# First raw-engine version of the fused DLRM tower: embedding gather, pairwise dot products and three-layer MLP with hand-written semaphores

A Trainium2 kernel in raw Bass, reviewed for correctness before it was run.

## The reference

~~~python
import numpy as np
import jax
import jax.numpy as jnp
def _softmax(x, axis=-1):
    return jax.nn.softmax(x, axis=axis)
def _gelu(x):
    return jax.nn.gelu(x, approximate=True)
def _silu(x):
    return jax.nn.silu(x)
def _sigmoid(x):
    return jax.nn.sigmoid(x)
def _layernorm(x, axis=-1, eps=1e-05):
    m = jnp.mean(x, axis=axis, keepdims=True)
    v = jnp.var(x, axis=axis, keepdims=True)
    return (x - m) / jnp.sqrt(v + eps)
def _scatter_add(tgt, idx, src, axis=0):
    return tgt.at[idx].add(src)
def _segment_sum(src, seg, n):
    return jax.ops.segment_sum(src, seg, n)
kernel_name = 'mk_dlrm_tower_d1_rec_r8_dc2d2c'
def setup_inputs(seed: int=0):
    np.random.seed(seed)
    _w = jnp.asarray
    def _rec_inputs():
        import jax
        import jax.numpy as jnp
        _tk = jax.random.key(seed)
        ids = jnp.stack([jax.random.randint(jax.random.fold_in(_tk, 200 + f), (512,), 0, v, jnp.int32) for f, v in enumerate([1250, 125000, 1250, 1250, 1000, 1250, 1250, 1000, 1000, 1250, 1250, 1000, 1000, 12500, 1250, 1000, 1250, 1250, 1250, 12500, 1000, 1000, 1000, 12500, 1250, 1000])], axis=1)
        tbl_0 = 0.05 * jax.random.normal(jax.random.fold_in(_tk, 500 + 0), (1250, 128), jnp.float32)
        tbl_1 = 0.05 * jax.random.normal(jax.random.fold_in(_tk, 500 + 1), (125000, 128), jnp.float32)
        tbl_2 = 0.05 * jax.random.normal(jax.random.fold_in(_tk, 500 + 2), (1250, 128), jnp.float32)
        tbl_3 = 0.05 * jax.random.normal(jax.random.fold_in(_tk, 500 + 3), (1250, 128), jnp.float32)
        tbl_4 = 0.05 * jax.random.normal(jax.random.fold_in(_tk, 500 + 4), (1000, 128), jnp.float32)
        tbl_5 = 0.05 * jax.random.normal(jax.random.fold_in(_tk, 500 + 5), (1250, 128), jnp.float32)
        tbl_6 = 0.05 * jax.random.normal(jax.random.fold_in(_tk, 500 + 6), (1250, 128), jnp.float32)
        tbl_7 = 0.05 * jax.random.normal(jax.random.fold_in(_tk, 500 + 7), (1000, 128), jnp.float32)
        tbl_8 = 0.05 * jax.random.normal(jax.random.fold_in(_tk, 500 + 8), (1000, 128), jnp.float32)
        tbl_9 = 0.05 * jax.random.normal(jax.random.fold_in(_tk, 500 + 9), (1250, 128), jnp.float32)
        tbl_10 = 0.05 * jax.random.normal(jax.random.fold_in(_tk, 500 + 10), (1250, 128), jnp.float32)
        tbl_11 = 0.05 * jax.random.normal(jax.random.fold_in(_tk, 500 + 11), (1000, 128), jnp.float32)
        tbl_12 = 0.05 * jax.random.normal(jax.random.fold_in(_tk, 500 + 12), (1000, 128), jnp.float32)
        tbl_13 = 0.05 * jax.random.normal(jax.random.fold_in(_tk, 500 + 13), (12500, 128), jnp.float32)
        tbl_14 = 0.05 * jax.random.normal(jax.random.fold_in(_tk, 500 + 14), (1250, 128), jnp.float32)
        tbl_15 = 0.05 * jax.random.normal(jax.random.fold_in(_tk, 500 + 15), (1000, 128), jnp.float32)
        tbl_16 = 0.05 * jax.random.normal(jax.random.fold_in(_tk, 500 + 16), (1250, 128), jnp.float32)
        tbl_17 = 0.05 * jax.random.normal(jax.random.fold_in(_tk, 500 + 17), (1250, 128), jnp.float32)
        tbl_18 = 0.05 * jax.random.normal(jax.random.fold_in(_tk, 500 + 18), (1250, 128), jnp.float32)
        tbl_19 = 0.05 * jax.random.normal(jax.random.fold_in(_tk, 500 + 19), (12500, 128), jnp.float32)
        tbl_20 = 0.05 * jax.random.normal(jax.random.fold_in(_tk, 500 + 20), (1000, 128), jnp.float32)
        tbl_21 = 0.05 * jax.random.normal(jax.random.fold_in(_tk, 500 + 21), (1000, 128), jnp.float32)
        tbl_22 = 0.05 * jax.random.normal(jax.random.fold_in(_tk, 500 + 22), (1000, 128), jnp.float32)
        tbl_23 = 0.05 * jax.random.normal(jax.random.fold_in(_tk, 500 + 23), (12500, 128), jnp.float32)
        tbl_24 = 0.05 * jax.random.normal(jax.random.fold_in(_tk, 500 + 24), (1250, 128), jnp.float32)
        tbl_25 = 0.05 * jax.random.normal(jax.random.fold_in(_tk, 500 + 25), (1000, 128), jnp.float32)
        _rk = jax.random.fold_in(_tk, 7)
        r_dense = -0.000520686 + 1.00062 * jax.random.normal(jax.random.fold_in(_rk, 101), (512, 128), jnp.float32)
        W_top1 = 0.0456912 * jax.random.normal(jax.random.fold_in(_tk, 801), (479, 512), jnp.float32)
        W_top2 = 0.0441942 * jax.random.normal(jax.random.fold_in(_tk, 802), (512, 256), jnp.float32)
        W_top3 = 0.0625 * jax.random.normal(jax.random.fold_in(_tk, 803), (256, 1), jnp.float32)
        b_top1 = jnp.zeros((512,), jnp.float32)
        b_top2 = jnp.zeros((256,), jnp.float32)
        return (r_dense, ids, tbl_0, tbl_1, tbl_2, tbl_3, tbl_4, tbl_5, tbl_6, tbl_7, tbl_8, tbl_9, tbl_10, tbl_11, tbl_12, tbl_13, tbl_14, tbl_15, tbl_16, tbl_17, tbl_18, tbl_19, tbl_20, tbl_21, tbl_22, tbl_23, tbl_24, tbl_25, W_top1, b_top1, W_top2, b_top2, W_top3)
    r_dense, ids, tbl_0, tbl_1, tbl_2, tbl_3, tbl_4, tbl_5, tbl_6, tbl_7, tbl_8, tbl_9, tbl_10, tbl_11, tbl_12, tbl_13, tbl_14, tbl_15, tbl_16, tbl_17, tbl_18, tbl_19, tbl_20, tbl_21, tbl_22, tbl_23, tbl_24, tbl_25, W_top1, b_top1, W_top2, b_top2, W_top3 = _rec_inputs()
    def _L0_rec_setup():
        import jax, jax.numpy as jnp
        import numpy as np
        B, NUM_EMBS, D = (2048, 26, 128)
        key = jax.random.key(seed)
        k1, k2 = jax.random.split(key)
        dense = jax.random.normal(k1, (B, D), dtype=jnp.float32)
        embs = jax.random.normal(k2, (B, NUM_EMBS, D), dtype=jnp.float32)
        return {'dense': dense, 'embs': embs}
    _L0_rec_all = _L0_rec_setup()
    _L0_rec_in = {k: v for k, v in _L0_rec_all.items() if k in ()}
    del _L0_rec_all
    return {'r_dense': r_dense, 'ids': ids, 'tbl_0': tbl_0, 'tbl_1': tbl_1, 'tbl_2': tbl_2, 'tbl_3': tbl_3, 'tbl_4': tbl_4, 'tbl_5': tbl_5, 'tbl_6': tbl_6, 'tbl_7': tbl_7, 'tbl_8': tbl_8, 'tbl_9': tbl_9, 'tbl_10': tbl_10, 'tbl_11': tbl_11, 'tbl_12': tbl_12, 'tbl_13': tbl_13, 'tbl_14': tbl_14, 'tbl_15': tbl_15, 'tbl_16': tbl_16, 'tbl_17': tbl_17, 'tbl_18': tbl_18, 'tbl_19': tbl_19, 'tbl_20': tbl_20, 'tbl_21': tbl_21, 'tbl_22': tbl_22, 'tbl_23': tbl_23, 'tbl_24': tbl_24, 'tbl_25': tbl_25, 'W_top1': W_top1, 'b_top1': b_top1, 'W_top2': W_top2, 'b_top2': b_top2, 'W_top3': W_top3}
def reference(r_dense, ids, tbl_0, tbl_1, tbl_2, tbl_3, tbl_4, tbl_5, tbl_6, tbl_7, tbl_8, tbl_9, tbl_10, tbl_11, tbl_12, tbl_13, tbl_14, tbl_15, tbl_16, tbl_17, tbl_18, tbl_19, tbl_20, tbl_21, tbl_22, tbl_23, tbl_24, tbl_25, W_top1, b_top1, W_top2, b_top2, W_top3):
    import jax
    import jax.numpy as jnp
    def _L0_rec_ref(dense, embs):
        import jax, jax.numpy as jnp
        import numpy as np
        B, NUM_EMBS, D = (2048, 26, 128)
        T = jnp.concatenate([dense[:, None, :], embs], axis=1)
        N = T.shape[1]
        Z = jnp.einsum('bnd,bmd->bnm', T, T)
        iu0, iu1 = jnp.triu_indices(N, k=1)
        return Z[:, iu0, iu1]
    e = jnp.stack([tbl_0[ids[:, 0]], tbl_1[ids[:, 1]], tbl_2[ids[:, 2]], tbl_3[ids[:, 3]], tbl_4[ids[:, 4]], tbl_5[ids[:, 5]], tbl_6[ids[:, 6]], tbl_7[ids[:, 7]], tbl_8[ids[:, 8]], tbl_9[ids[:, 9]], tbl_10[ids[:, 10]], tbl_11[ids[:, 11]], tbl_12[ids[:, 12]], tbl_13[ids[:, 13]], tbl_14[ids[:, 14]], tbl_15[ids[:, 15]], tbl_16[ids[:, 16]], tbl_17[ids[:, 17]], tbl_18[ids[:, 18]], tbl_19[ids[:, 19]], tbl_20[ids[:, 20]], tbl_21[ids[:, 21]], tbl_22[ids[:, 22]], tbl_23[ids[:, 23]], tbl_24[ids[:, 24]], tbl_25[ids[:, 25]]], axis=1)
    z = _L0_rec_ref(r_dense, e)
    z = z.reshape(z.shape[0], -1)
    h = jnp.concatenate([z, r_dense], axis=1)
    h = jnp.maximum(h @ W_top1 + b_top1, 0.0)
    h = jnp.maximum(h @ W_top2 + b_top2, 0.0)
    y = h @ W_top3
    return y
_drawn_inputs = setup_inputs
def setup_inputs(seed=0):
    import zlib
    import numpy as np
    out = dict(_drawn_inputs(seed))
    spreads = {'b_top1': (0.0, 0.1), 'b_top2': (0.0, 0.1)}
    factors = {}
    for name, (base, spread) in spreads.items():
        noise = np.random.default_rng([zlib.crc32(name.encode()), seed]).standard_normal(out[name].shape)
        drawn = base * np.exp(spread * noise) if base else spread * noise
        out[name] = jnp.asarray(drawn.astype(out[name].dtype))
    for name, factor in factors.items():
        out[name] = (out[name] * factor).astype(out[name].dtype)
    return out
~~~

## The kernel

A first version; none has passed the check yet.

The kernel gathers 26 embedding rows per sample with indirect DMAs and transposes them on the TensorEngine. It computes all pairwise dot products of four samples per matmul, then spreads the diagonal blocks into a layout on which the first MLP layer is a plain accumulation. Batches of 128 samples run in hardware loops on each engine, with VectorE and ScalarE sharing the PSUM evacuations. The last batch is split into two 64-sample passes to shorten the tail. Hand-placed semaphores order everything, and gathers for the next batch overlap compute on the current one.

~~~python
from contextlib import ExitStack
import concourse.bass as bass
from concourse import mybir
VOCABS = [1250, 125000, 1250, 1250, 1000, 1250, 1250, 1000, 1000, 1250, 1250, 1000, 1000, 12500, 1250, 1000,
          1250, 1250, 1250, 12500, 1000, 1000, 1000, 12500, 1250, 1000]
P = 128
B = 512
F = len(VOCABS)
V = F + 1
HALF = 64
TILE = 2 * HALF
TILES = B // TILE
CHUNKS = HALF * F // P
PIECES = 4
PS = HALF // PIECES
OWN = PS * F // P
GROUP = 4
GROUPS = PS // GROUP
QUAD = 32
SLOTS = (F + 3) // 4
H1, H2 = 512, 256
N1, N2 = H1 // P, H2 // P
BANK = 512
def program(nc, table, ids, row_base, dense_t, w1_pairs, w1_dense, b1, w2, b2, w3, y):
    f32, i32, u32 = mybir.dt.float32, mybir.dt.int32, mybir.dt.uint32
    ALU = mybir.AluOpType
    ACT = mybir.ActivationFunctionType
    with ExitStack() as ctx:
        def sb(name, shape, dt=f32):
            return ctx.enter_context(nc.sbuf_tensor(name, shape, dt))
        def ps(name, shape):
            return ctx.enter_context(nc.psum_tensor(name, shape, f32))
        def sem(name):
            return ctx.enter_context(nc.semaphore(name))
        ids_sb = sb("ids_sb", [P, B // HALF, CHUNKS], i32)
        base_sb = sb("base_sb", [P, CHUNKS], i32)
        all_rows = sb("all_rows", [P, B // HALF, CHUNKS], i32)
        rows = sb("rows", [P, 2, CHUNKS], i32)
        gathered = sb("gathered", [P, 2, CHUNKS, P])
        ident = sb("ident", [P, P])
        dense_sb = sb("dense_sb", [P, B])
        vecs = sb("vecs", [P, 2, HALF, QUAD])
        pairs = sb("pairs", [P, SLOTS, TILE])
        w1p_sb = sb("w1p_sb", [P, SLOTS, H1])
        w1d_sb = sb("w1d_sb", [P, H1])
        b1_sb = sb("b1_sb", [P, N1])
        w2_sb = sb("w2_sb", [P, N1, H2])
        b2_sb = sb("b2_sb", [P, N2])
        w3_sb = sb("w3_sb", [P, N2])
        h1_sb = sb("h1_sb", [P, N1, TILE])
        h2_sb = sb("h2_sb", [P, N2, TILE])
        y_sb = sb("y_sb", [1, B])
        turned = ps("turned", [P, PIECES, BANK])
        dots = ps("dots", [P, 2, GROUPS, P])
        h1_ps = ps("h1_ps", [P, 2, BANK])
        h2_ps = turned[:, 0:N2, 0:TILE]
        y_ps = turned[0:1, N2, 0:TILE]
        ids_in = sem("ids_in")
        base_in = sem("base_in")
        dense_in = sem("dense_in")
        w1_in = sem("w1_in")
        w2_in = sem("w2_in")
        ident_zero = sem("ident_zero")
        ident_ready = sem("ident_ready")
        rows_found = sem("rows_found")
        half_begun = sem("half_begun")
        rows_ready = sem("rows_ready")
        landed = [sem(f"landed{c}") for c in range(2 * CHUNKS)]
        turned_ready = sem("turned_ready")
        vecs_dve = sem("vecs_dve")
        vecs_act = sem("vecs_act")
        dense_cols = sem("dense_cols")
        dots_ready = sem("dots_ready")
        pairs_zero = sem("pairs_zero")
        pairs_dve = sem("pairs_dve")
        pairs_act = sem("pairs_act")
        h1_sum = sem("h1_sum")
        h1_dve = sem("h1_dve")
        h1_act = sem("h1_act")
        h2_sum = sem("h2_sum")
        h2_dve = sem("h2_dve")
        h2_act = sem("h2_act")
        y_sum = sem("y_sum")
        y_ready = sem("y_ready")
        stored = sem("stored")
        def piece_parts(k):
            for i in range(OWN):
                yield 1 + OWN * k + i, 0, P, i * P
            yield 0, QUAD * k, QUAD * (k + 1), OWN * P
        def evacuate(copy, half, k):
            src = turned[:, k, 0:PS * F].rearrange("p (s f) -> p s f", f=F)
            return copy(vecs[:, half, k * PS:(k + 1) * PS, 0:F], src)
        def spread(copy, half, k, quads):
            for j in quads:
                for q in range(4):
                    n = (F - q + 3) // 4
                    s0 = half * HALF + k * PS + j
                    cols = dots[QUAD * j:QUAD * j + F, k % 2, :, V * j + 1 + q:V * j + 1 + q + 4 * (n - 1) + 1:4]
                    dst = pairs[QUAD * q:QUAD * q + F, 0:n, s0:s0 + PS - GROUP + 1:GROUP]
                    last = copy(dst, cols.rearrange("p g t -> p t g"))
            return last
        block = ctx.enter_context(nc.Block())
        @block.sync
        def _(sp):
            sp.dma_start(ids_sb[:, :], ids).then_inc(ids_in, 16)
            sp.dma_start(dense_sb[:, :], dense_t).then_inc(dense_in, 16)
            sp.dma_start(w1p_sb[:, :, :], w1_pairs).then_inc(w1_in, 16)
            sp.dma_start(w1d_sb[:, :], w1_dense).then_inc(w1_in, 16)
            sp.dma_start(w2_sb[:, :, :], w2).then_inc(w2_in, 16)
            sp.wait_ge(y_ready, TILES + 1)
            sp.dma_start(y, y_sb[:, :]).then_inc(stored, 16)
            sp.wait_ge(stored, 16)
        @block.gpsimd
        def _(pool):
            nc.gpsimd.memset(ident[:, :], 0.0).then_inc(ident_zero, 1)
            pool.wait_ge(ident_zero, 1)
            nc.gpsimd.affine_select(out=ident[:, :], in_=ident[:, :], compare_op=ALU.not_equal, fill=1.0,
                                    base=0, pattern=[[-1, P]], channel_multiplier=1).then_inc(ident_ready, 1)
            with pool.Fori(0, TILES) as t:
                for half in range(2):
                    pool.wait_ge(rows_ready, 2 * t + half + 1)
                    pool.sem_inc(half_begun, 1)
                    for c in range(CHUNKS):
                        nc.gpsimd.indirect_dma_start(
                            gathered[:, half, c, :], None, table,
                            bass.IndirectOffsetOnAxis(rows[:, half, c:c + 1].bitcast(u32), 0),
                        ).then_inc(landed[half * CHUNKS + c], 16)
        @block.tensor
        def _(pe):
            def transposes(t, half, k):
                for c, a, b, col in piece_parts(k):
                    if a == 0:
                        pe.wait_ge(landed[half * CHUNKS + c], 16 * t + 16)
                    last = nc.tensor.transpose(turned[:, k, col:col + b - a], gathered[a:b, half, c, :],
                                               ident[a:b, a:b])
                last.then_inc(turned_ready, 1)
            def dot_products(t, half, k):
                n = 8 * t + 4 * half + k
                pe.wait_ge((vecs_dve, vecs_act)[k % 2], 4 * t + 2 * half + k // 2 + 1)
                if 4 * half + k >= 2:
                    pe.wait_ge(pairs_dve, n - 1)
                    pe.wait_ge(pairs_act, n - 1)
                for g in range(GROUPS):
                    at = k * PS + g * GROUP
                    group = vecs[:, half, at:at + GROUP, :]
                    last = nc.tensor.matmul(dots[:, k % 2, g, 0:GROUP * V], group.rearrange("p s v -> p (s v)"),
                                            group[:, :, 0:V], start=True, stop=True)
                last.then_inc(dots_ready, 1)
            def mlp(t, passes, half, halves):
                lo, n = half * HALF, halves * HALF
                pieces = 8 * t + 4 * (half + halves)
                pe.wait_ge(pairs_dve, pieces)
                pe.wait_ge(pairs_act, pieces)
                dense = vecs[:, half:half + halves, :, F]
                for i in range(N1):
                    units = h1_ps[:, i // 2, i % 2 * TILE:i % 2 * TILE + n]
                    nc.tensor.matmul(units, w1d_sb[:, i * P:(i + 1) * P], dense, start=True, stop=False)
                    for s in range(SLOTS):
                        last = nc.tensor.matmul(units, w1p_sb[:, s, i * P:(i + 1) * P],
                                                pairs[:, s, lo:lo + n], start=False, stop=s == SLOTS - 1)
                    if i % 2:
                        last.then_inc(h1_sum, 1)
                pe.wait_ge(h1_dve, passes + 1)
                pe.wait_ge(h1_act, passes + 1)
                for o in range(N2):
                    for i in range(N1):
                        last = nc.tensor.matmul(h2_ps[:, o, 0:n], w2_sb[:, i, o * P:(o + 1) * P],
                                                h1_sb[:, i, 0:n], start=i == 0, stop=i == N1 - 1)
                    last.then_inc(h2_sum, 1)
                pe.wait_ge(h2_dve, passes + 1)
                pe.wait_ge(h2_act, passes + 1)
                for o in range(N2):
                    last = nc.tensor.matmul(y_ps[0:1, 0:n], w3_sb[:, o:o + 1], h2_sb[:, o, 0:n],
                                            start=o == 0, stop=o == N2 - 1)
                last.then_inc(y_sum, 1)
                pe.wait_ge(y_ready, passes + 1)
            def half_tile(t, half):
                transposes(t, half, 0)
                for k in range(1, PIECES):
                    transposes(t, half, k)
                    if k == 1 and half == 0:
                        pe.wait_ge(dense_cols, t + 1)
                    dot_products(t, half, k - 1)
                dot_products(t, half, PIECES - 1)
            pe.wait_ge(ident_ready, 1)
            pe.wait_ge(pairs_zero, 1)
            pe.wait_ge(w1_in, 32)
            pe.wait_ge(w2_in, 64)
            with pe.Fori(0, TILES - 1) as t:
                half_tile(t, 0)
                half_tile(t, 1)
                mlp(t, t, 0, 2)
            half_tile(TILES - 1, 0)
            mlp(TILES - 1, TILES - 1, 0, 1)
            half_tile(TILES - 1, 1)
            mlp(TILES - 1, TILES, 1, 1)
        @block.vector
        def _(dve):
            copy = nc.vector.tensor_copy
            def place_rows(t, half):
                copy(rows[:, half, :], all_rows[:, bass.ds(2 * t + half, 1), :].rearrange("p a c -> p (a c)")
                     ).then_inc(rows_ready, 1)
            def half_tile(t, half):
                def vectors(k):
                    dve.wait_ge(turned_ready, 8 * t + 4 * half + k + 1)
                    evacuate(copy, half, k).then_inc(vecs_dve, 1)
                def products(k):
                    dve.wait_ge(dots_ready, 8 * t + 4 * half + k + 1)
                    spread(copy, half, k, (0, 1)).then_inc(pairs_dve, 1)
                vectors(0)
                if half == 0:
                    dve.wait_ge(h1_sum, 2 * t)
                products(0)
                vectors(2)
                products(1)
                products(2)
                products(PIECES - 1)
            def mlp(passes, n, y_at):
                dve.wait_ge(h1_sum, 2 * passes + 1)
                for i in (0, 1):
                    last = nc.vector.tensor_scalar(h1_sb[:, i, 0:n], h1_ps[:, 0, i * TILE:i * TILE + n],
                                                   b1_sb[:, i:i + 1], 0.0, ALU.add, ALU.max)
                last.then_inc(h1_dve, 1)
                dve.wait_ge(h2_sum, N2 * passes + 1)
                nc.vector.tensor_scalar(h2_sb[:, 0, 0:n], h2_ps[:, 0, 0:n], b2_sb[:, 0:1], 0.0,
                                        ALU.add, ALU.max).then_inc(h2_dve, 1)
                dve.wait_ge(y_sum, passes + 1)
                copy(y_sb[0:1, bass.ds(y_at, n)], y_ps[0:1, 0:n]).then_inc(y_ready, 1)
            dve.wait_ge(ids_in, 16)
            dve.wait_ge(base_in, 16)
            base_all = base_sb[:, :].unsqueeze(1).to_broadcast([P, B // HALF, CHUNKS])
            nc.vector.tensor_tensor(all_rows[:, :, :], ids_sb[:, :, :], base_all, ALU.add).then_inc(rows_found, 1)
            dve.wait_ge(rows_found, 1)
            place_rows(0, 0)
            place_rows(0, 1)
            nc.vector.memset(pairs[:, :, :], 0.0)
            nc.vector.memset(vecs[:, :, :, :], 0.0).then_inc(pairs_zero, 1)
            dve.wait_ge(pairs_zero, 1)
            dve.wait_ge(w2_in, 64)
            with dve.Fori(0, TILES - 1) as t:
                for half in range(2):
                    half_tile(t, half)
                    place_rows(t + 1, half)
                mlp(t, TILE, t * TILE)
            t = TILES - 1
            for half in range(2):
                half_tile(t, half)
                mlp(t + half, HALF, t * TILE + half * HALF)
        @block.scalar
        def _(act):
            def copy(dst, src):
                return nc.scalar.activation(dst, src, ACT.Copy)
            act.dma_start(base_sb[:, :], row_base).then_inc(base_in, 16)
            act.dma_start(b1_sb[:, :], b1).then_inc(w2_in, 16)
            act.dma_start(b2_sb[:, :], b2).then_inc(w2_in, 16)
            act.dma_start(w3_sb[:, :], w3).then_inc(w2_in, 16)
            def half_tile(t, half):
                def vectors(k):
                    act.wait_ge(turned_ready, 8 * t + 4 * half + k + 1)
                    evacuate(copy, half, k).then_inc(vecs_act, 1)
                def products(k):
                    act.wait_ge(dots_ready, 8 * t + 4 * half + k + 1)
                    spread(copy, half, k, (2, 3)).then_inc(pairs_act, 1)
                if half == 0:
                    act.wait_ge(h1_sum, 2 * t)
                    src = dense_sb[:, bass.ds(t * TILE, TILE)].rearrange("p (h s) -> p h s", h=2)
                    copy(vecs[:, :, :, F], src).then_inc(dense_cols, 1)
                vectors(1)
                products(0)
                products(1)
                vectors(3)
                products(2)
                products(PIECES - 1)
            def mlp(passes, n):
                act.wait_ge(h1_sum, 2 * passes + 2)
                for i in (2, 3):
                    last = nc.scalar.activation(h1_sb[:, i, 0:n], h1_ps[:, 1, (i - 2) * TILE:(i - 2) * TILE + n],
                                                ACT.Relu, bias=b1_sb[:, i:i + 1])
                last.then_inc(h1_act, 1)
                act.wait_ge(h2_sum, N2 * passes + 2)
                nc.scalar.activation(h2_sb[:, 1, 0:n], h2_ps[:, 1, 0:n], ACT.Relu,
                                     bias=b2_sb[:, 1:2]).then_inc(h2_act, 1)
            act.wait_ge(dense_in, 16)
            act.wait_ge(pairs_zero, 1)
            act.wait_ge(w2_in, 64)
            with act.Fori(0, TILES - 1) as t:
                half_tile(t, 0)
                half_tile(t, 1)
                mlp(t, TILE)
            half_tile(TILES - 1, 0)
            mlp(TILES - 1, HALF)
            half_tile(TILES - 1, 1)
            mlp(TILES, HALF)
def kernel(**inputs):
    import numpy as np
    import concourse.bacc as bacc
    from concourse.bass_utils import run_bass_kernel_spmd
    x = {name: np.asarray(a) for name, a in inputs.items()}
    def chunked(a):
        a = a.reshape(-1, PIECES, PS * F)
        own = a[:, :, :OWN * P].reshape(-1, PIECES * OWN, P)
        shared = a[:, :, OWN * P:].reshape(-1, 1, P)
        return np.ascontiguousarray(np.concatenate([shared, own], axis=1).transpose(2, 0, 1))
    first = np.cumsum([0] + VOCABS[:-1]).astype(np.int32)
    w1 = x["W_top1"]
    pair_row = {pair: r for r, pair in enumerate(zip(*np.triu_indices(V, k=1)))}
    w1_pairs = np.zeros((P, SLOTS, H1), w1.dtype)
    for m in range(1, V):
        for n in range(m):
            r = pair_row[(0, n + 1)] if m == F else pair_row[(n + 1, m + 1)]
            w1_pairs[QUAD * ((m - 1) % 4) + n, (m - 1) // 4] = w1[r]
    n_pairs = V * F // 2
    arrays = {
        "table": np.concatenate([x[f"tbl_{f}"] for f in range(F)]),
        "ids": chunked(x["ids"]),
        "row_base": chunked(np.tile(first, (HALF, 1)))[:, 0, :],
        "dense_t": np.ascontiguousarray(x["r_dense"].T),
        "w1_pairs": w1_pairs,
        "w1_dense": np.ascontiguousarray(w1[n_pairs:]),
        "b1": np.ascontiguousarray(x["b_top1"].reshape(N1, P).T),
        "w2": np.ascontiguousarray(x["W_top2"].reshape(N1, P, H2).transpose(1, 0, 2)),
        "b2": np.ascontiguousarray(x["b_top2"].reshape(N2, P).T),
        "w3": np.ascontiguousarray(x["W_top3"].reshape(N2, P).T),
    }
    nc = bacc.Bacc("TRN2", target_bir_lowering=False, num_devices=1)
    aps = [nc.dram_tensor(name, a.shape, mybir.dt.from_np(a.dtype), kind="ExternalInput").ap()
           for name, a in arrays.items()]
    y = nc.dram_tensor("y", (1, B), mybir.dt.float32, kind="ExternalOutput").ap()
    program(nc, *aps, y)
    r = run_bass_kernel_spmd(nc, [arrays], core_ids=[0])
    return r.results[0]["y"].reshape(B, 1)
~~~

## The check

The check is the build for the chip, then a run in the instruction-level simulator with its race detector on. The run must end, and the outputs must be finite and agree with the reference within bounds. The ways it can end:

A. it passes
B. a data race: two accesses to the same memory (SBUF, PSUM or DRAM) that nothing orders, a PSUM bank conflict among them
C. a semaphore race: a wait that different increments can meet, or an increment or clear that is not ordered with a wait and can change what the wait sees
D. deadlock or hang: instructions wait on each other for ever, whether the build finds the cycle, the simulator stops, or the run times out
E. NaN or inf turns up in an output or on the way
F. wrong values: finite, but they differ from the reference by more than the check allows
G. a read of memory that was never written or still holds another tile's data, or an access out of bounds
H. the build refuses the kernel: no space, an operand or instruction that the hardware rules do not allow, or a check of the builder such as low-precision accumulation
I. the chip stops the program with an error

## The review, before the run

Sizes: `CHUNKS`=13, `PS`=16, `OWN`=3, `SLOTS`=7, `TILES`=4. PSUM is 4 (`turned`) + 2 (`dots`) + 2 (`h1_ps`) = 8 banks, exactly full. SBUF needs well under 100 KiB per partition. There are 53 semaphores.

**Gather buffers.** The Pool engine overwrites `gathered[:, half]` after `pool.wait_ge(rows_ready, 2 * t + half + 1)`. DVE raises that count in `place_rows(t + 1, half)`, after `products(PIECES - 1)` has waited for that half's last `dots_ready`. PE issues every transpose of the half before that matmul, and the Trainium skill's TensorE page says matmuls finish in program order. The increments total 2 + 6 = 8, and the last wait is 8. All 13 `landed` semaphores are waited on per half, chunk 0 at k=0 where `a == 0`. The offsets in `rows` are therefore consumed before DVE rewrites them. `half_begun` is never waited on and is harmless.

**turned.** Piece k uses bank k. `dot_products` waits for `4 * t + 2 * half + k // 2 + 1` on the semaphore of the engine that evacuated k, two increments per half each. Every bank is drained before the next half or `h2_ps`/`y_ps` reuses it. The MLP's reuse of banks 0 to 2 is closed by the waits on `h2_dve`, `h2_act` and `y_ready`.

**dots.** Piece n reuses the bank of piece n-2 and waits for n-1 on both `pairs_dve` and `pairs_act`. The two pieces that skip the wait follow an `mlp` that waited for all earlier pieces: 8t+8 in the loop, 28 and 32 at the end. DVE reads partitions 0–63 and ACT 64–127 of the same bank concurrently. The Trainium skill's PSUM page says different quadrants of one bank do not collide.

**pairs, vecs, h1_sb, h2_sb.** Both engines wait `h1_sum >= 2t` before rewriting `pairs`; ACT does so before the dense columns too. At t=3 that is 6, three finished passes. Vector rewrites in `vecs` are ordered by `turned_ready`, since the earlier dot products precede it on PE. DVE and ACT write interleaved but disjoint columns of `pairs` (j = 0,1 against 2,3) and of `vecs` (0:26 against 26). A byte-exact detector accepts that.

**Deadlock.** PE runs T0 T1 D0 T2 D1 T3 D2 D3. DVE runs V0 P0 V2 P1 P2 P3. ACT runs dense V1 P0 P1 V3 P2 P3. D2 needs V2 and both P0s; D3 needs V3 and both P1s. Each is reachable. There are five passes: `h1_sum` reaches 10, the last wait is 10, and `y_ready` reaches 5 = `TILES + 1`.

**Shared DMA semaphores.** `w1_in` (2×16) and `w2_in` (4×16) are waited on only at full totals, 32 and 64.

**Same-engine reads after writes.** `ident` and `all_rows` each have a wait between writer and reader.

**Accumulation.** Groups sharing an `h1_ps` bank run one after another, so a later `start=True` clears bits only of a finished group.

**Indices.** Sample 16k+4g+j lands at `s0`+4g. Column 27j+m with m=1+q+4t goes to quad (m-1)%4, slot (m-1)//4, matching `w1_pairs`. The m = 1..26 values are covered once; the largest column is 107 of 108 written. The shared chunk's partition 32k+r fills columns 384–415, so all 416 are written. The largest `all_rows` index is 7.

**Uninitialised reads.** `pairs` and `vecs` are zeroed, including rows 26–31 of each quad and slot 6 for q=2,3. Unused products are finite and meet zero weights. Row ids stay far below 2^24, so the integer add is exact.

**Least trust.** First is the 32-row transpose `gathered[a:b, half, c, :]` with `ident[a:b, a:b]`, which starts at partition 96 for k=3. The TensorE page lists 0/32/64/96 as legal starts, but a builder could be stricter. Second are matmuls whose moving operand is 3-D, `group[:, :, 0:V]`, against a 2-D output of the same 108 columns. Both look legal, and no row-tile transpose runs next to another into the same bank. Third is the DVE/ACT sharing of a `dots` bank, safe only if the detector works per quadrant.

Chances: A 68, B 9, C 3, D 3, E 1, F 3, G 2, H 10, I 1.

Forecast: A

## The result

The version passed the check.

## Why

The version passed, so the build accepted it, the run ended, the detector reported no race and the values were within bounds. No earlier try and no run with a part left out is shown. Which wait is indispensable is therefore read from the code, and every slip below is not run.

**`dots` banks.** Piece n reuses the bank of piece n-2. `pe.wait_ge(pairs_dve, n - 1)` and its `pairs_act` twin mean that pieces 0 to n-2 have been spread. The guard is `if 4 * half + k >= 2:`. Written as `k >= 2`, it would, in the loop's tiles, let piece 8t+4 overwrite bank 0 with nothing ordering it after ScalarE's reads of piece 8t+2, which is a race. VectorE's reads would still be ordered, because its `products(2)` stands before the evacuation that the second half's D0 waits for on `vecs_dve`. From the second tile on, the two pieces that do skip the wait follow an `mlp` that has waited for all 8t earlier pieces; in the first tile there are none.

**One increment for eight copies.** `spread` makes two j times four q copies, and only `last` carries the increment. This relies on VectorE and ScalarE each finishing their instructions in the order in which they take them. The same reliance lets `pairs_zero`, attached to the second memset, stand for both. The simulator accepted this form.

**Two readers in one `dots` bank.** VectorE takes `(0, 1)`, partitions 0 to 63, and ScalarE takes `(2, 3)`, partitions 64 to 127. The quadrants never meet. The pass shows that the check does not report such a pair. Splitting by q instead of j would put both engines in the same quadrants of one bank.

**Order of work on each engine.** The PE issues the transposes of piece k+1 before the dot products of piece k. VectorE runs `vectors(2)` before `products(1)` and `products(2)`. If `products(2)` came before `vectors(2)`, VectorE would wait on `dots_ready` for piece 2. The PE would wait on `vecs_dve` for the evacuation that stands later in VectorE's code, and the run would hang.

**Gather reuse.** `place_rows(t + 1, half)` stands after `half_tile(t, half)`. That ends with `products(PIECES - 1)`, whose `dots_ready` count follows every transpose of the half on the PE. All thirteen `landed` counts of the half have been met by then, so both the offsets and `gathered[:, half]` are free. Placed before `half_tile`, the new gathers could overwrite rows still to be transposed.

**Dense column.** ScalarE writes column F for both halves once per tile, and `pe.wait_ge(dense_cols, t + 1)` stands before the first dot product. Without it the matmul could read zeros or the previous tile's column.

**Layout.** Column 27j+m goes to quad (m-1)%4 and slot (m-1)//4, where `w1_pairs` holds its weight. The four q counts, 7, 7, 6 and 6, cover m = 1 to 26 once each. The memsets make the remaining rows and slots finite, and their weights are zero. Without the `pairs` memset, the first layer's matmuls would read rows of `pairs` that were never written, even though their weights are zero.

Not every wait carries weight. The PE's final `pe.wait_ge(y_ready, passes + 1)` guards bank 2. The next writer of that bank, T2, already follows D0, which waits for a VectorE evacuation issued after the `y_sb` copy. On the same in-order reliance, that order would hold without it.

The evidence does not settle how close the values came to the bounds, how fast the kernel is, or how it fares on other inputs.

## On a chip

The transposes mix 128-row matmuls with a 32-row one at partition 32k into the same bank. The Trainium skill's PSUM page reports collisions for different row tiles of one tiling mode and clean runs for two engines in different quadrants; it gives no measurement of this mixed case, so that point stays open for a chip run. No chip run is shown.

## The review in hindsight

The forecast was right. What decided it was counting waits against increments with real numbers: n-1 on both `pairs` semaphores for a two-bank ring, 8t+8 before the pieces that skip the wait (the 28 and 32 named beside it precede no such piece), five passes giving `h1_sum` = 10, and the D2 and D3 dependencies in the engine orders. Those counts closed the race and hang suspicions by named lines.

There is also a real gap. The review gave program order as the reason on the PE only. `spread` issues eight copies and increments on the last one, and the two memsets share one increment, yet the review never said what makes that last increment cover the earlier writes on VectorE and ScalarE. The form relies on those engines finishing their instructions in order, and that should have had its own line.

Its sentence "The MLP's reuse of banks 0 to 2 is closed by the waits on `h2_dve`, `h2_act` and `y_ready`" is correct. It did not notice that for bank 2 the order also follows from D0's wait on `vecs_dve`.

The three least-trusted places were the 32-row transpose, the 3-D moving operand and the shared `dots` bank. The build and the simulator accepted all three.

## What to carry to other kernels

In a hand-synchronised ring of two buffers, write out which piece last used the buffer and check that the wait count covers that piece for every engine that read it, including the pieces at a half or trip boundary that skip the wait. Where one increment stands for several instructions, name what makes the last one finish after all the others on that engine. List each engine's order of work side by side and check that every wait's producer stands before any wait that depends on it. When two engines read one PSUM bank with nothing ordering them, check that they never share a 32-partition quadrant.
